# A change to a kernel

A Trainium2 kernel in raw Bass. Each change is traced through the code before it is run; then its result is given, and at the end why.

## The inputs

From the reference program:

~~~python
kernel_name = 'mk_gnn_ffn_d2_gnn_r8_4e29ac'
~~~

The reference program's inputs, by name, type and shape:

~~~text
x: float32 [1250, 512]
src: int32 [41250]
dst: int32 [41250]
edge_weight: float32 [41250]
L0_gnn_W: float32 [512, 512]
L0_ffn_ln1_g: float32 [512]
L0_ffn_ln1_b: float32 [512]
L0_ffn_wq: float32 [512, 512]
L0_ffn_wk: float32 [512, 512]
L0_ffn_wv: float32 [512, 512]
L0_ffn_wo: float32 [512, 512]
L0_ffn_ln2_g: float32 [512]
L0_ffn_ln2_b: float32 [512]
L0_ffn_wr: float32 [512, 64]
L0_ffn_w1: float32 [64, 512, 256]
L0_ffn_b1: float32 [64, 256]
L0_ffn_w2: float32 [64, 256, 512]
L0_ffn_b2: float32 [64, 512]
L1_gnn_W_l: float32 [512, 512]
L1_gnn_b_l: float32 [512]
L1_gnn_W_r: float32 [512, 512]
L1_gnn_gamma: float32 [512]
L1_gnn_beta: float32 [512]
L1_ffn_Wr: float32 [512, 8]
L1_ffn_W1: float32 [8, 512, 256]
L1_ffn_b1: float32 [8, 256]
L1_ffn_W2: float32 [8, 256, 512]
L1_ffn_b2: float32 [8, 512]
~~~

## The kernel

This version passes the check below. Parts that the changes do not touch are left out, as marked.

~~~python
from contextlib import ExitStack
import concourse.bass as bass
from concourse import mybir
F32 = mybir.dt.float32
BF16 = mybir.dt.bfloat16
F16 = mybir.dt.float16
I16 = mybir.dt.int16
U16 = mybir.dt.uint16
I32 = mybir.dt.int32
U32 = mybir.dt.uint32
ALU = mybir.AluOpType
ACT = mybir.ActivationFunctionType
AX = mybir.AxisListType
N = 1250
# ... lines 15 to 35 left out
TOP = 2
# ... lines 37 to 47 left out
PLACES = NT * 128
# ... lines 49 to 73 left out
def keep_busy(pe, T, bank, n):
    ones = T.ones_bf[:, 0:128]
    for _ in range(n):
        pe.matmul(T.ps[:, bank, :].rearrange("p (t e) -> p t e", t=4), ones, ones.unsqueeze(1).to_broadcast([P, 4, 128]),
                  start=True, stop=True)
def transpose_group(pe, T, rows, ready, S, use, g, first=0, banks=8):
# ... lines 80 to 93 left out
def copy_group(act, T, out, S, use, g, first=0, banks=8):
# ... lines 95 to 122 left out
def row_moments(dve, link, T, rows, t, var_ready):
    link(dve.bn_stats(T.stats[:], rows[:, t, :]))
    link(dve.bn_aggr(T.moments[:, t, :], T.stats[:]))
    dve.tensor_scalar(T.spread[:, t:t + 1], T.moments[:, t, 1:2], EPS, None, ALU.add).then_inc(var_ready, 1)
def row_roots(act, T, S, use, tiles):
    for t in tiles:
        act.wait_ge(S.rows_var, use * NT + t + 1)
        act.activation(T.std[:, t:t + 1], T.spread[:, t:t + 1], ACT.Sqrt).then_inc(S.rows_std, 1)
def normalize(dve, link, T, out, rows, t, gain=None, shift=None):
    link(dve.reciprocal(T.rstd[:, t:t + 1], T.std[:, t:t + 1]))
    if gain is None:
        return dve.tensor_scalar(out[:, t, :], rows[:, t, :], T.moments[:, t, 0:1], T.rstd[:, t:t + 1],
                                 ALU.subtract, ALU.mult)
    link(dve.scalar_tensor_tensor(out=out[:, t, :], in0=rows[:, t, :], scalar=T.moments[:, t, 0:1], in1=gain,
                                  op0=ALU.subtract, op1=ALU.mult))
    return dve.scalar_tensor_tensor(out=out[:, t, :], in0=out[:, t, :], scalar=T.rstd[:, t:t + 1], in1=shift,
                                    op0=ALU.mult, op1=ALU.add)
# ... lines 140 to 143 left out
def prepare_edges(dve, link, T, S):
# ... lines 145 to 147 left out
    link(dve.tensor_scalar(T.hi_f, T.src_f, float(P // 2), 1.0 / P, ALU.subtract, ALU.mult))
    link(dve.tensor_scalar(T.hi_f, T.hi_f, TO_WHOLE, None, ALU.add))
    link(dve.tensor_scalar(T.hi_f, T.hi_f, TO_WHOLE, None, ALU.subtract))
    dve.scalar_tensor_tensor(out=T.lo_row, in0=T.hi_f, scalar=-float(P), in1=T.src_f, op0=ALU.mult, op1=ALU.add)
# ... lines 152 to 154 left out
    dve.tensor_scalar(T.base_rows, T.ones[:NG, :], T.group_min, None, ALU.mult)
# ... lines 156 to 159 left out
def edge_columns(dve, link, T, S):
# ... lines 161 to 166 left out
    link(dve.scalar_tensor_tensor(out=T.hi_col, in0=T.hi_col, scalar=float(WD), in1=T.dst_col,
                                  op0=ALU.mult, op1=ALU.add))
# ... lines 169 to 176 left out
def graph_convolution(nc, T, S, A):
# ... lines 178 to 181 left out
    def visits(engine, name, body, before=None, after=None):
# ... lines 183 to 207 left out
    with nc.Block() as block:
# ... lines 209 to 273 left out
        def _(dve):
# ... lines 275 to 292 left out
            def next_cells(done):
                dve.wait_ge(S.pass_step, done + 1)
                dve.scalar_tensor_tensor(out=T.rel_col, in0=T.rel_col, scalar=float(WD - 1), in1=T.rel_col,
                                         op0=ALU.subtract, op1=ALU.mult).then_inc(S.pass_step, 1)
# ... lines 297 to 300 left out
            def begin_pass(r):
# ... lines 302 to 305 left out
                dve.scalar_tensor_tensor(out=T.cell_col, in0=T.rel_col, scalar=0.0, in1=T.cell_any,
                                         op0=ALU.is_le, op1=ALU.mult).then_inc(S.pass_step, 1)
# ... lines 308 to 370 left out
        def _(act):
# ... lines 372 to 432 left out
            for t in range(NT):
                for half in range(2):
                    act.wait_ge(S.xf_var, 2 * t + half + 1)
                    act.activation(T.std[:, t:t + 1], T.spread[:, t:t + 1], ACT.Sqrt).then_inc(S.xf_std, 1)
# ... lines 437 to 439 left out
        def _(pe):
# ... lines 441 to 464 left out
            keep_busy(pe, T, 7, 22)
            pe.wait_ge(S.ident_ready, 1)
            turn(0)
            keep_busy(pe, T, 7, 4)
# ... lines 469 to 511 left out
            for t in range(NT):
# ... lines 513 to 520 left out
                for g in groups_after(t):
                    if g == len(GROUPS) - 1:
                        pe.wait_ge(S.agg_used, NT - 1)
                        keep_busy(pe, T, (NT - 2) % 2, 14)
# ... lines 525 to 540 left out
def gates(dve, link, T):
    link(dve.tensor_scalar(T.gate[:, :, 0], T.gap[:], 1.0, None, ALU.add))
    link(dve.reciprocal(T.gate[:, :, 0], T.gate[:, :, 0]))
    link(dve.tensor_tensor(T.gate[:, :, 1], T.gate[:, :, 0], T.gap[:], ALU.mult))
# ... lines 545 to 566 left out
def positions(dve, link, T, experts):
    for j in range(TOP):
        for b in range(2):
            last = dve.tensor_tensor(T.picked[:, 5 * b:5 * b + 5, 0:experts], T.onehot[:, j, 5 * b:5 * b + 5, 0:experts],
                                     T.ps[:P, 2 + b, 0:5 * experts].rearrange("p (t e) -> p t e", t=5), ALU.mult)
        link(last)
        link(dve.tensor_reduce(T.position[:, :, j], T.picked[:, :, 0:experts], AX.X, ALU.add))
def gate_rows(dve, link, T, experts, ready):
    dve.tensor_tensor(T.picked[:, :, 0:experts], T.onehot[:, 0, :, 0:experts],
                      T.gate[:, :, 0].unsqueeze(2).to_broadcast([P, NT, experts]), ALU.mult)
    link(dve.tensor_tensor(T.gate_rows[:, :, 0:experts], T.onehot[:, 1, :, 0:experts],
                           T.gate[:, :, 1].unsqueeze(2).to_broadcast([P, NT, experts]), ALU.mult))
# ... lines 579 to 584 left out
def place_tiles_of(pool, T, place, columns, ready):
    for j in range(TOP):
        pool.tensor_tensor(T.place_columns[:, j, :, 1, :], place[:, j, :, 0:columns],
                           T.tile_iota[:].unsqueeze(2).to_broadcast([P, NT, columns]), ALU.mult).then_inc(ready, 1)
# ... lines 589 to 619 left out
def token_ids(dve, link, T, bank, rows, columns):
    link(dve.tensor_scalar(T.ids_low[:rows, 0:columns], T.ps[:rows, bank, 0:columns], float(EMPTY), None, ALU.add))
    return dve.scalar_tensor_tensor(out=T.ids[:rows, 0:columns], in0=T.ps[:rows, bank, columns:2 * columns], scalar=float(P),
                                    in1=T.ids_low[:rows, 0:columns], op0=ALU.mult, op1=ALU.add)
def choice_ids(dve, link, T, bank, choice_bank, rows, columns):
    place, low = T.place_ids[:rows, 0:columns], T.ps[:rows, bank, 0:columns]
    link(dve.tensor_scalar(place, low, float(NT), float(NOWHERE), ALU.mult, ALU.add))
    link(dve.tensor_tensor(place, T.ps[:rows, bank, columns:2 * columns], place, ALU.add))
    return dve.scalar_tensor_tensor(out=T.sids[:rows, 0:columns], in0=T.ps[:rows, choice_bank, 0:columns],
                                    scalar=float(PLACES), in1=place, op0=ALU.mult, op1=ALU.add)
# ... lines 630 to 645 left out
def projections(nc, T, S, A):
    with nc.Block() as block:
        @block.sync
        def _(sp):
            sp.dma_start(T.w_v, A.L0_ffn_wv.rearrange("(k p) n -> p k n", k=KD)).then_inc(S.wv_loaded, 16)
            feats = T.feats.rearrange("p k n -> p (k n)")
            for j in range(TOP):
                spare = A.y1[j * PLACES + NT * P:(j + 1) * PLACES].rearrange("(p t) d -> p (t d)", t=NT)
                for c0, c1 in ((0, KD * N), (KD * N, NT * D)):
                    sp.dma_start(spare[:, c0:c1], feats[0:128 - P, 0:c1 - c0]).then_inc(S.rows_filled, 16)
            for j in range(TOP):
                filled = A.y0[j * PLACES:(j + 1) * PLACES].rearrange("(p t) d -> p (t d)", t=NT)
# ... lines 658 to 710 left out
def attention(nc, T, S, A):
# ... lines 712 to 745 left out
    with nc.Block() as block:
# ... lines 747 to 753 left out
        def _(pe):
# ... lines 755 to 802 left out
            for n in range(len(steps) + 2):
                if kept(n):
                    scores(n)
                if n == 0:
                    keep_busy(pe, T, 6, 18)
# ... lines 808 to 846 left out
        def _(dve):
            link = Chain(dve, S.dve_chain, T.dve_at)
            def first_maximum(n):
# ... lines 850 to 854 left out
                dve.tensor_scalar(T.neg_max[:, slot:slot + 1], T.last_max[:, n % 2:n % 2 + 1], T.row_max[:, slot:slot + 1],
                                  -SCALE, ALU.max, ALU.mult).then_inc(S.max_ready, 1)
            def second_maximum(n):
# ... lines 858 to 860 left out
                dve.tensor_scalar(T.neg_max[:, slot:slot + 1], T.row_max[:, slot:slot + 1], -SCALE, None, ALU.mult)\
# ... lines 862 to 869 left out
            def output(n):
# ... lines 871 to 873 left out
                dve.tensor_tensor(T.ot[:, m, t * P:(t + 1) * P], T.ps[:, bank_of((VALUES, n)), 0:P], T.inverse_t[:, n % 2, :],
                                  ALU.mult).then_inc(S.dve_emptied, 1)
# ... lines 876 to 891 left out
def routed_layers(nc, T, T2, S, A):
    FK = F0 // 128
    PEEL, SLOTS, LAG = 4, 4, 6
# ... lines 895 to 935 left out
    with nc.Block() as block:
        @block.sync
        def _(sp):
# ... lines 939 to 946 left out
                sp.wait_ge(S.x2_rows, t0 + n)
                for p0, p1 in ((0, 120), (120, P)):
                    sp.dma_start(A.rows0.rearrange("(t p) d -> p t d", t=NT)[p0:p1, t0:t0 + n], T.rows_a[p0:p1, t0:t0 + n])\
                      .then_inc(S.rows_stored, 16)
            sp.wait_ge(S.rows_stored, 96)
            sp.wait_ge(S.table_made, TOP)
            for slot in range(SLOTS):
                sp.wait_ge(S.ex_loaded[slot], 16)
            for slot in range(EARLY, WS):
                load_expert(sp, T, S, A, slot, slot)
            with sp.Fori(0, E0 // WS - 1) as q:
                for slot in range(WS):
                    sp.wait_ge(S.ey_done, q * WS + (slot + 1))
                    load_expert(sp, T, S, A, q * WS + (slot + WS), slot)
            sp.dma_start(T.w_a, A.L1_gnn_W_l.rearrange("(m p) n -> p m n", m=KD)).then_inc(S.wl_loaded, 16)
            sp.dma_start(T.w_b, A.L1_gnn_W_r.rearrange("(m p) n -> p m n", m=KD)).then_inc(S.wl_loaded, 16)
            sp.dma_start(T.b2_rows, A.L0_ffn_b2).then_inc(S.b2_loaded, 16)
            for slot in range(SLOTS):
                sp.wait_ge(S.ey_stored[slot], 16 * E0 // SLOTS)
            for i in range(NT // 2):
                for j, rows in enumerate((T.all_a, T.all_c)):
                    sp.dma_start(rows[:, 2 * i:2 * i + 2],
                                 A.y0[j * PLACES:(j + 1) * PLACES].rearrange("(p t) d -> p t d", t=NT)[:, 2 * i:2 * i + 2])\
                      .then_inc(S.y_gathered[i], 16)
            sp.dma_start(T.w_r1, A.L1_ffn_Wr.rearrange("(k p) e -> p k e", k=KD)).then_inc(S.wr_loaded, 16)
            sp.wait_ge(S.sums_done, KD * 3)
            sp.dma_start(T.w1, A.L1_ffn_W1.rearrange("e (k p) f -> p e k f", k=KD)).then_inc(S.w12_loaded, 16)
            sp.dma_start(T.w2, A.L1_ffn_W2.rearrange("e (k p) n -> p e k n", k=F1 // 128)).then_inc(S.w12_loaded, 16)
            sp.wait_ge(S.conv_done, KD * 3)
            sp.dma_start(T.b1, A.L1_ffn_b1.rearrange("(o e) f -> o (e f)", o=1).to_broadcast([BR, E1 * F1]))\
              .then_inc(S.b11_loaded, 16)
            sp.dma_start(T.b2, A.L1_ffn_b2.rearrange("(o e) n -> o (e n)", o=1).to_broadcast([BR, E1 * D]))\
              .then_inc(S.b11_loaded, 16)
            for t0, n in GROUPS[:2]:
                sp.wait_ge(S.f_rows, t0 + n)
                for p0, p1 in ((0, 120), (120, P)):
                    sp.dma_start(A.rows1.rearrange("(p t) d -> p t d", t=NT)[p0:p1, t0:t0 + n], T.rows_b[p0:p1, t0:t0 + n])\
                      .then_inc(S.rows_stored, 16)
            sp.wait_ge(S.ry_last, 64)
            for i in range(NT // 2):
                for j, rows in enumerate((T.all_a, T.all_d)):
                    sp.dma_start(rows[:, 2 * i:2 * i + 2],
                                 A.y1[j * PLACES:(j + 1) * PLACES].rearrange("(p t) d -> p t d", t=NT)[:, 2 * i:2 * i + 2])\
                      .then_inc(S.y_gathered[i], 16)
        @block.gpsimd
        def _(pool):
            def gather(e):
                if e >= SLOTS:
                    pool.wait_ge(S.ex_turned, e - SLOTS + 1)
                pool.indirect_dma_start(T.ex[:CAP, e % SLOTS, :], None, A.rows0,
                                        bass.IndirectOffsetOnAxis(ap=T.ids[:CAP, e:e + 1], axis=0),
                                        bounds_check=N - 1, oob_is_err=False).then_inc(S.ex_loaded[e % SLOTS], 16)
            def scatter(e):
                pool.wait_ge(S.ey_copied, e + 1)
                pool.indirect_dma_start(A.y0, bass.IndirectOffsetOnAxis(ap=T.sids[:CAP, e:e + 1], axis=0),
                                        T.ey[:CAP, e % SLOTS, :], None,
                                        bounds_check=TOP * PLACES - 1, oob_is_err=False).then_inc(S.ey_stored[e % SLOTS], 16)
            for t in range(NT):
                pool.wait_ge(S.wo_used, t + 1)
                pool.tensor_tensor(T.x[:, t, :], T.x[:, t, :], T.rows_b[:, t, :], ALU.add)
            pool.wait_ge(S.chosen, 2)
            place_tiles_of(pool, T, T.onehot, E0, S.placed)
            pool.wait_ge(S.ids_ready, 1)
            pool.wait_ge(S.rows_stored, 96)
            for e in range(E0 + LAG):
                if e < E0:
                    gather(e)
                if e >= LAG:
                    scatter(e - LAG)
            def token_column(q, r):
                pool.tensor_copy(T.ex_ids[:, r % 4:r % 4 + 1], T.ids[:, bass.ds(q * 4 + r, 1)]).then_inc(S.rx_ids_ready, 1)
            def place_column(q, r, c):
                pool.tensor_copy(T.ey_ids[:, c:c + 1], T2.sids[:, bass.ds(q * 4 + r, 1)]).then_inc(S.rx_ids_ready, 1)
            def block_gather(q, r):
                pool.indirect_dma_start(T.rx[:, r % 4, :], None, A.rows1,
                                        bass.IndirectOffsetOnAxis(ap=T.ex_ids[:, r % 4:r % 4 + 1], axis=0),
                                        bounds_check=N - 1, oob_is_err=False).then_inc(S.rx_loaded[r % 4], 16)
            def block_scatter(q, r, stored):
                if r + 1 < 8:
                    wait_count(pool, S.ry_stored[(r + 1) % 4], q, 16, 16 * ((r + 1) // 4))
                pool.wait_ge(S.ry_copied, q * 4 + (r + 1))
                place_column(q, r + 1, (r + 1) % 4 if r + 1 < 8 else 4)
                pool.indirect_dma_start(A.y1, bass.IndirectOffsetOnAxis(ap=T.ey_ids[:, r % 4:r % 4 + 1], axis=0),
                                        T.ry[:, r % 4, :], None, bounds_check=TOP * PLACES - 1, oob_is_err=False)\
                    .then_inc(stored, 16)
            def block_turn(q, r):
                wait_count(pool, S.rx_turned, q, 4, r - 2)
                pool.wait_ge(S.rx_ids_ready, q * 8 + (r + 1 if r < 4 else 2 * r - 3))
                token_column(q, r + 1)
                block_gather(q, r)
                if not isinstance(q, int) or r >= 4:
                    block_scatter(q, r - 4, S.ry_stored[r % 4])
            for t in range(NT):
                pool.wait_ge(S.conv_copied, t + 1)
                pool.tensor_tensor(T.x[:, t, :], T.x[:, t, :], T.rows_b[:, t, :], ALU.add).then_inc(S.conv_added, 1)
            pool.wait_ge(S.f_rows, NT)
            pool.dma_start(A.rows1.rearrange("(p t) d -> p t d", t=NT)[:, NT - 2:], T.rows_b[:, NT - 2:]).then_inc(S.tail_stored, 16)
            pool.wait_ge(S.ids_ready, 2)
            pool.wait_ge(S.table_made, 2 * TOP)
            token_column(0, 0)
            pool.wait_ge(S.rows_stored, 160)
            pool.wait_ge(S.tail_stored, 16)
            for r in range(4):
                block_turn(0, r)
            pool.wait_ge(S.blocks_ready, 1)
            loops = loops_of(pool)
            with pool.Fori(0, loops) as q:
                for r in range(4, 8):
                    block_turn(q, r)
            for r in range(4, 8):
                block_turn(loops, r)
            for r in range(8, 12):
                pool.wait_ge(S.rx_ids_ready, loops * 8 + (r + 5))
                block_scatter(loops, r - 4, S.ry_last)
        @block.tensor
        def _(pe):
            def turn(q, r):
                wait_count(pe, S.ex_loaded[r % SLOTS], q, 16 * WS // SLOTS, 16 * (r // SLOTS + 1))
                wait_count(pe, S.ex_turned_copied, q, WS, r - 1)
                for k in range(KD):
                    last = pe.transpose(T.ps[:, r % 2, k * CAP:(k + 1) * CAP], T.ex[:CAP, r % SLOTS, k * 128:(k + 1) * 128],
                                        T.ident[:CAP, :CAP])
                last.then_inc(S.ex_turned, 1)
            def hidden(q, r):
                wait_count(pe, S.ex_turned_copied, q, WS, r + 1)
                wait_count(pe, S.ew_loaded[r % WS], q, 32, 32 * (r // WS + 1))
                wait_count(pe, S.eh_ready, q, WS, r - 1)
                for f in range(FK):
                    for k in range(KD):
                        last = pe.matmul(T.ps[:, 2 + r % 2, f * CAP:(f + 1) * CAP],
                                         T.ew1[r % WS][:, k, f * 128:(f + 1) * 128], T.ex_t[:, r % 2, k, :],
                                         start=(k == 0), stop=(k == KD - 1))
                last.then_inc(S.eh_done, 1)
            def output(q, r):
                wait_count(pe, S.eh_ready, q, WS, r + 1)
                wait_count(pe, S.ey_copied, q, WS, r - 1)
                for f in range(FK):
                    last = pe.matmul(T.ps[:CAP, 4 + r % 2, :], T.eh[:, r % 2, f, :], T.ew2[r % WS][:, f, :],
                                     start=(f == 0), stop=(f == FK - 1))
                last.then_inc(S.ey_done, 1)
            def step(q, r):
                hidden(q, r)
                if not is_last(q, r):
                    turn(q, r + 1)
                if not isinstance(q, int) or WS * q + r > 0:
                    output(q, r - 1)
            def logits(g):
                pe.wait_ge(S.tiles_copied, turns_before(1) + (g + 1) * KD)
                if g == 0:
                    pe.wait_ge(S.wr_loaded, 16)
                for t in tiles_of(g):
                    for k in range(KD):
                        last = pe.matmul(logits_of(t), T.router_feats[:, k, t * P:(t + 1) * P], T.w_r[:, k, :],
                                         start=(k == 0), stop=(k == KD - 1))
                last.then_inc(S.logits_done, 1)
            pe.wait_ge(S.wo_loaded, 16)
            for t in range(NT):
                if t >= 2:
                    pe.wait_ge(S.wo_used, t - 1)
                for k in range(KD):
                    last = pe.matmul(T.ps[:P, t % 2, :], T.ot[:, k, t * P:(t + 1) * P], T.w_b[:, k, :],
                                     start=(k == 0), stop=(k == KD - 1))
                last.then_inc(S.wo_done, 1)
                for g in groups_after(t - 1):
                    logits(g)
                if t < NT - 1:
                    for g in groups_after(t):
                        transpose_group(pe, T, T.rows_a, S.x2_rows, S, 1, g, 2, 4)
            transpose_group(pe, T, T.rows_a, S.x2_rows, S, 1, 1, 2, 4)
            keep_busy(pe, T, 0, 4)
            logits(1)
            transpose_group(pe, T, T.rows_a, S.x2_rows, S, 1, 2, 2, 4)
            keep_busy(pe, T, 0, 4)
# ... lines 1120 to 1126 left out
            keep_busy(pe, T, 0, 20)
# ... lines 1128 to 1131 left out
            keep_busy(pe, T, 0, 8)
# ... lines 1133 to 1137 left out
            keep_busy(pe, T, 0, 6)
# ... lines 1139 to 1190 left out
                    last = sum_of(j, k)
                    if turns:
                        transpose_one(pe, T, T.rows_a, S, 2, *turns.pop(0), 2, 2)
                last.then_inc(S.sums_done, 1)
            for m in range(KD):
                for c, (c0, n) in enumerate(CHUNKS):
                    j = 3 * m + c
                    if j < 8:
                        pe.wait_ge(S.means_ready, min(j + 9, KD * 3) if j < 4 else j + 1)
                    else:
                        pe.wait_ge(S.conv_relu, j - 7)
                    for k in range(KD):
                        pe.matmul(T.ps[:, bank_of(j), 0:n], T.wl_t[:, 1, k, m * 128:(m + 1) * 128],
                                  T.feats[:, k, c0:c0 + n], start=(k == 0), stop=False)
                    if j == 0:
                        pe.wait_ge(S.means_ready, KD * 3)
                    for k in range(KD):
                        last = pe.matmul(T.ps[:, bank_of(j), 0:n], T.wl_t[:, 0, k, m * 128:(m + 1) * 128],
                                         T.means[:, k, c0:c0 + n], start=False, stop=(k == KD - 1))
                    last.then_inc(S.conv_done, 1)
            def block_turn(q, r):
                wait_count(pe, S.rx_loaded[r % SLOTS1], q, 16, 16 * (r // SLOTS1 + 1))
                wait_count(pe, S.rx_copied, q, 4, r - 1)
                for k in range(KD):
                    last = pe.transpose(T.ps[:, r % 2, k * BR:(k + 1) * BR], T.rx[:, r % SLOTS1, k * 128:(k + 1) * 128], T.ident[:])
                last.then_inc(S.rx_turned, 1)
            def block_hidden(q, r):
                e = expert_of(pe, q, r)
                wait_count(pe, S.rx_copied, q, 4, r + 1)
                wait_count(pe, S.rh_summed, q, 4, r - 1)
                for k in range(KD):
                    last = pe.matmul(T.ps[:, 2 + r % 2, 0:F1], T.rx_t[:, r % 2, k, :],
                                     T.w1[:, bass.ds(e, 1), k, :].rearrange("p o f -> p (o f)"),
                                     start=(k == 0), stop=(k == KD - 1))
                last.then_inc(S.rh_done, 1)
            def turn_hidden(q, r):
                wait_count(pe, S.rh_ready, q, 4, r + 1)
                wait_count(pe, S.rh_copied, q, 4, r - 1)
                for f in range(FK1):
                    last = pe.transpose(T.ps[:, 4 + r % 2, f * BR:(f + 1) * BR], T.rh[:, r % 2, f * 128:(f + 1) * 128], T.ident[:])
                last.then_inc(S.rh_turned, 1)
            def block_output(q, r):
                e = expert_of(pe, q, r)
                wait_count(pe, S.rh_copied, q, 4, r + 1)
                wait_count(pe, S.ry_copied, q, 4, r - 1)
                for f in range(FK1):
                    last = pe.matmul(T.ps[:, 6 + r % 2, :], T.rh_t[:, r % 2, f, :],
                                     T.w2[:, bass.ds(e, 1), f, :].rearrange("p o n -> p (o n)"),
                                     start=(f == 0), stop=(f == FK1 - 1))
                last.then_inc(S.ry_done, 1)
            def block_step(q, r, last=False):
                if not is_first(q, r):
                    turn_hidden(q, r - 1)
                block_hidden(q, r)
                if not last:
                    block_turn(q, r + 1)
                if not is_first(q, r):
                    block_output(q, r - 1)
            def logits_in(i):
                pe.wait_ge(S.f_copied, (i + 1) * KD // 2)
                pe.wait_ge(S.tiles_copied, turns_before(3) + (i + 1) * KD // 2)
                for t in (2 * i, 2 * i + 1):
                    for k in range(KD):
                        last = pe.matmul(second_logits(t), T.feats[:, k, t * P:(t + 1) * P], T.w_r1[:, k, :],
                                         start=(k == 0), stop=(k == KD - 1))
                last.then_inc(S.logits_done, 1)
            def conv_rows_of(t, parts):
                for m in parts:
                    last = pe.transpose(T.ps[:P, t % 3, m * 128:(m + 1) * 128], T.conv[:, m, t * P:(t + 1) * P], T.ident[:])
                return last
            pe.wait_ge(S.conv_relu, KD * 3)
            pe.wait_ge(S.conv_normed, KD - 1)
            for t in range(3):
                conv_rows_of(t, range(KD - 1))
            keep_busy(pe, T, 7, 12)
            pe.wait_ge(S.conv_normed, KD)
            pe.wait_ge(S.wr_loaded, 32)
            for t in range(NT):
                if t == 4:
                    pe.wait_ge(S.conv_normed, KD + 1)
                if t >= 3:
                    pe.wait_ge(S.conv_copied, t - 2)
                conv_rows_of(t, range(KD) if t >= 3 else (KD - 1,)).then_inc(S.conv_turned, 1)
            pe.wait_ge(S.conv_copied, NT - 1)
            keep_busy(pe, T, 1, 4)
            for i in range(NT // 2):
                transpose_pair(pe, T, S, i)
                if i == NT // 2 - 1:
                    pe.wait_ge(S.conv_copied, NT)
                else:
                    keep_busy(pe, T, 1, 3)
                logits_in(i)
            pe.wait_ge(S.chosen, 3)
            for t in range(SPLIT):
                pe.matmul(T.ps[:, 1, 0:E1], T.ones_bf[:, 0:BR], T2.onehot[:, TOP, t, 0:E1], start=(t == 0), stop=False)
            count_in_parts(pe, T2, E1, SPLIT, 2, S.chosen, S.counted)
            for t in range(SPLIT, NT):
                last = pe.matmul(T.ps[:, 1, 0:E1], T.ones_bf[:, 0:BR], T2.onehot[:, TOP, t, 0:E1], start=False, stop=(t == NT - 1))
            last.then_inc(S.counted, 1)
            keep_busy(pe, T, 0, 24)
            pe.wait_ge(S.partitions_placed, TOP + 1)
            pe.wait_ge(S.placed, 1 + TOP + 1)
            make_numbers(pe, T2, 7, 0, NT // 2)
            pe.wait_ge(S.placed, 1 + TOP + 2)
            make_numbers(pe, T2, 7, NT // 2, NT).then_inc(S.table_made, 1)
            make_choices(pe, T2, 3, BR, T2.place, NB).then_inc(S.table_made, 1)
            keep_busy(pe, T, 0, 24)
            pe.wait_ge(S.w12_loaded, 32)
            block_turn(0, 0)
            pe.wait_ge(S.blocks_ready, 1)
            end = blocks(pe, block_step)
            turn_hidden(*end)
            block_output(*end)
        @block.scalar
        def _(act):
            for t in range(NT):
                row_roots(act, T, S, 1, [t])
                for g in groups_after(t):
                    if g < len(GROUPS) - 1:
                        copy_group(act, T, T.router_feats, S, 1, g, 2, 4)
            act.preload_act_table(ACT.Exp)
            copy_group(act, T, T.router_feats, S, 1, len(GROUPS) - 1, 2, 4)
            act.wait_ge(S.gap_ready, 1)
            act.activation(T.gap[:], T.gap[:], ACT.Exp).then_inc(S.gap_exp, 1)
            act.wait_ge(S.chosen, 2)
            place_partitions(act, T, T.onehot, E0, S.partitions_placed)
            act.wait_ge(S.columns_turned, 1)
            act.activation(T.feature[:], T.ps[:, 4, FK * E0:FK * E0 + 3 * KD].rearrange("p (i m) -> p i m", m=KD), ACT.Copy)
            act.activation(T.eb1, T.ps[:, 4, 0:FK * E0].rearrange("p (f e) -> p f e", f=FK), ACT.Copy).then_inc(S.eb1_ready, 1)
            act.preload_act_table(ACT.Gelu_apprx_tanh)
            act.wait_ge(S.gates_turned, 1)
            for b in range(3):
                n = min(4, NT - 4 * b)
                act.activation(T.gates_t[:, 4 * b * P:(4 * b + n) * P], T.ps[:E0, 4 + b, 0:n * P], ACT.Copy)
            act.wait_ge(S.eb1_ready, 1)
            def step(q, r):
                wait_count(act, S.eh_done, q, WS, r + 1)
                wait_count(act, S.ey_done, q, WS, r - 1)
                for f in range(FK):
                    last = act.activation(T.eh[:, r % 2, f, :], T.ps[:, 2 + r % 2, f * CAP:(f + 1) * CAP],
                                          ACT.Gelu_apprx_tanh, bias=T.eb1[:, f, bass.ds(q * WS + r, 1)])
                last.then_inc(S.eh_ready, 1)
            experts(act, step)
            banks = (6, 7, 0, 1, 2, 3, 4, 5)
            for i in range(2):
                for k in range(KD):
                    act.wait_ge(S.wl_turned, KD * i + k + 1)
                    act.activation(T.wl_t[:, i, k, :], T.ps[:, banks[KD * i + k], :], ACT.Copy).then_inc(S.wl_copied, 1)
            def counts(t):
                act.activation(T.ct_f[:, t], T.ct[:, t], ACT.Copy).then_inc(S.ct_ready, 1)
            for t in range(2):
                gate_matrices(act, T, t, S.moe_done, S.diagonals_ready)
            counts(0)
            for t in range(NT):
                if t + 1 < NT:
                    counts(t + 1)
                row_roots(act, T, S, 2, [t])
                if t + 2 < NT:
                    gate_matrices(act, T, t + 2, S.moe_done, S.diagonals_ready)
            for g in range(len(GROUPS)):
                copy_group(act, T, T.feats, S, 2, g, 2, 2)
            for m in range(KD):
                for c, (c0, n) in enumerate(CHUNKS):
                    j = 3 * m + c
                    act.wait_ge(S.conv_done, j + 1)
                    act.activation(T.conv[:, m, c0:c0 + n], T.ps[:, bank_of(j), 0:n], ACT.Relu, bias=T.feature[:, 0, m:m + 1])\
                       .then_inc(S.conv_relu, 1)
                act.wait_ge(S.bn_var, m + 1)
# ... lines 1359 to 1379 left out
            def scaled(t):
                act.wait_ge(S.shifts_ready, t + 1)
                act.activation(T.rows_b[:, t, :], T.x[:, t, :], ACT.Identity, bias=T.spread[:, t:t + 1], scale=T.rstd[:, t:t + 1])\
# ... lines 1383 to 1412 left out
        def _(dve):
# ... lines 1414 to 1443 left out
            dve.wait_ge(S.logits_done, 2)
            choose_of(dve, link, T, E0, 0, SPLIT, logits_of, S.chosen)
            dve.wait_ge(S.logits_done, 3)
            choose_of(dve, link, T, E0, SPLIT, NT, logits_of, S.chosen)
            dve.tensor_tensor(T.gap[:], T.top[:, :, 1], T.top[:, :, 0], ALU.subtract).then_inc(S.gap_ready, 1)
            dve.wait_ge(S.counted, 1)
            positions(dve, link, T, E0)
            place_in_rows(dve, T, CAP, T.position, S.placed)
            keep = T.keep
            link(dve.tensor_scalar(keep[:], T.position[:], float(CAP), None, ALU.is_lt))
            dve.wait_ge(S.gap_exp, 1)
            gates(dve, link, T)
            link(dve.tensor_tensor(T.gate[:], T.gate[:], keep[:], ALU.mult))
            dve.wait_ge(S.table_made, 1)
            token_ids(dve, link, T, 7, CAP, E0).then_inc(S.ids_ready, 1)
            gate_rows(dve, link, T, E0, S.gates_ready)
            dve.wait_ge(S.table_made, 2)
            link(choice_ids(dve, link, T, 7, 1, CAP, E0))
            turned(0, 0)
            experts(dve, step)
            output(LOOPS, (E0 - 1) - WS * LOOPS)
            for t in range(NT):
                dve.wait_ge(S.bias_done, t + 1)
                dve.tensor_tensor(T.x[:, t, :], T.ps[:P, 6 + t % 2, :], T.x[:, t, :], ALU.add).then_inc(S.bias_added, 1)
            dve.wait_ge(S.bias_added, NT)
            def add(t):
                dve.wait_ge(S.moe_done, t + 1)
                dve.tensor_tensor(T.x[:, t, :], T.ps[:P, t % 2, :], T.x[:, t, :], ALU.add).then_inc(S.moe_added, 1)
                dve.wait_ge(S.moe_added, t + 1)
                row_moments(dve, link, T, T.x, t, S.rows_var)
            def normalized(t):
                dve.wait_ge(S.rows_std, 2 * NT + t + 1)
                normalize(dve, link, T, T.rows_a, T.x, t).then_inc(S.conv_rows, 1)
            for t in range(NT):
                add(t)
                if t > 0:
                    normalized(t - 1)
            normalized(NT - 1)
            for m in range(KD):
                for c, (c0, n) in enumerate(CHUNKS):
                    j = 3 * m + c
                    dve.wait_ge(S.sums_done, j + 1)
                    dve.tensor_tensor(T.means[:, m, c0:c0 + n], T.ps[:, bank_of(j), 0:n], T.rdeg[:, c0:c0 + n], ALU.mult)\
                       .then_inc(S.means_ready, 1)
            for m in range(KD):
                for c, (c0, n) in enumerate(CHUNKS):
                    dve.wait_ge(S.conv_relu, 3 * m + c + 1)
                    last = dve.bn_stats(T.bn_parts[:, m, c, :], T.conv[:, m, c0:c0 + n])
                link(last)
                mean, scale, shift = T.bn_moments[:, m, 0:1], T.bn_scale[:, m:m + 1], T.bn_shift[:, m:m + 1]
                link(dve.bn_aggr(T.bn_moments[:, m, :], T.bn_parts[:, m].rearrange("p c s -> p (c s)")))
                dve.tensor_scalar(T.bn_std[:, m:m + 1], T.bn_moments[:, m, 1:2], EPS, None, ALU.add).then_inc(S.bn_var, 1)
                dve.wait_ge(S.bn_root, m + 1)
                link(dve.reciprocal(scale, T.bn_std[:, m:m + 1]))
                link(dve.tensor_tensor(scale, scale, T.feature[:, 1, m:m + 1], ALU.mult))
                link(dve.tensor_tensor(shift, mean, scale, ALU.mult))
                dve.tensor_tensor(shift, T.feature[:, 2, m:m + 1], shift, ALU.subtract).then_inc(S.bn_ready, 1)
            def block_turned(q, r):
                wait_count(dve, S.rx_turned, q, 4, r + 1)
                wait_count(dve, S.rh_done, q, 4, r - 1)
                dve.tensor_copy(T.rx_t[:, r % 2], T.ps[:, r % 2, :].rearrange("p (k c) -> p k c", k=KD)).then_inc(S.rx_copied, 1)
            def block_hidden(q, r):
                e = expert_of(dve, q, r)
                wait_count(dve, S.rh_done, q, 4, r + 1)
                wait_count(dve, S.rh_ready, q, 4, r - 1)
                dve.tensor_tensor(T.rh_sum[:, r % 2, :], T.ps[:, 2 + r % 2, 0:F1],
                                  T.b1_of[:, bass.ds(e, 1), :].rearrange("p o f -> p (o f)"), ALU.add).then_inc(S.rh_summed, 1)
            def block_output(q, r):
                e = expert_of(dve, q, r)
                wait_count(dve, S.ry_done, q, 4, r + 1)
                wait_count(dve, S.ry_stored[r % SLOTS1], q, 16, 16 * (r // SLOTS1))
                dve.tensor_tensor(T.ry[:, r % SLOTS1, :], T.ps[:, 6 + r % 2, :],
                                  T.b2_of[:, bass.ds(e, 1), :].rearrange("p o n -> p (o n)"), ALU.add).then_inc(S.ry_copied, 1)
            def block_step(q, r, last=False):
                block_hidden(q, r)
                if not last:
                    block_turned(q, r + 1)
                if not is_first(q, r):
                    block_output(q, r - 1)
            def shift_of(t):
                mean, rstd = T.moments[:, t, 0:1], T.rstd[:, t:t + 1]
                dve.wait_ge(S.rows_std, 3 * NT + t + 1)
                link(dve.reciprocal(rstd, T.std[:, t:t + 1]))
                dve.scalar_tensor_tensor(out=T.spread[:, t:t + 1], in0=mean, scalar=-1.0, in1=rstd, op0=ALU.mult, op1=ALU.mult)\
                   .then_inc(S.shifts_ready, 1)
            for t in range(NT):
                dve.wait_ge(S.conv_added, t + 1)
                row_moments(dve, link, T, T.x, t, S.rows_var)
                if t > 0:
                    shift_of(t - 1)
                if t in (4, 6, 8):
                    copy_pair_low(dve, T, S, (t - 4) // 2)
            shift_of(NT - 1)
            for i in (3, 4):
                copy_pair_low(dve, T, S, i)
            one, other = T.expert_iota[:, 0:E1].unsqueeze(1), T.expert_iota[:, 0:E1].unsqueeze(2)
            link(dve.scalar_tensor_tensor(out=T2.place_number, in0=T.part_number[:].to_broadcast([P, NT]), scalar=float(NT),
                                          in1=T.tile_iota[:], op0=ALU.mult, op1=ALU.add))
            link(dve.tensor_scalar(T2.place_number, T2.place_number, float(NOWHERE - N), None, ALU.add))
            dve.memset(T2.sids[:, NB:], 0)
            dve.tensor_tensor(T2.lower, one.to_broadcast([P, E1, E1]), other.to_broadcast([P, E1, E1]), ALU.is_lt)
            dve.wait_ge(S.logits_done, 7)
            choose_of(dve, link, T2, E1, 0, SPLIT, second_logits, S.chosen)
            dve.wait_ge(S.logits_done, 8)
            choose_of(dve, link, T2, E1, SPLIT, NT, second_logits, S.chosen)
            dve.tensor_tensor(T.gap[:], T.top[:, :, 1], T.top[:, :, 0], ALU.subtract).then_inc(S.gap_ready, 1)
            dve.wait_ge(S.counted, 3)
            totals, first = T.totals[:P], T.first_block[:P, 0:E1]
            link(dve.tensor_tensor(T2.below, T.row_starts[:P].unsqueeze(1).to_broadcast([P, E1, BLOCKS]),
                                   T.ps[:P, 1, 0:E1].unsqueeze(2).to_broadcast([P, E1, BLOCKS]), ALU.is_lt))
            link(dve.tensor_reduce(totals, T2.below, AX.X, ALU.add))
            link(dve.tensor_tensor(T2.fewer, T2.lower, totals.unsqueeze(1).to_broadcast([P, E1, E1]), ALU.mult))
            link(dve.tensor_reduce(first, T2.fewer, AX.X, ALU.add))
            for b in range(2):
                last = dve.scalar_tensor_tensor(out=T2.slots[:, 5 * b:5 * b + 5, :], in0=first.unsqueeze(1).to_broadcast([P, 5, E1]),
                                                scalar=float(BR), in1=T.ps[:P, 2 + b, 0:5 * E1].rearrange("p (t e) -> p t e", t=5),
                                                op0=ALU.mult, op1=ALU.add)
            link(last)
            for j in range(TOP):
                last = dve.tensor_tensor(T2.slot_of[:, j], T2.onehot[:, j, :, 0:E1], T2.slots, ALU.mult)
            link(last)
            for j in range(TOP):
                last = dve.tensor_reduce(T.position[:, :, j], T2.slot_of[:, j], AX.X, ALU.add)
            link(last)
            within, row = T.keep, T.scratch
            link(dve.tensor_scalar(within[:], T.position[:], (BR - 1) / 2, 1.0 / BR, ALU.subtract, ALU.mult))
            link(dve.tensor_scalar(within[:], within[:], TO_WHOLE, None, ALU.add))
            link(dve.tensor_scalar(within[:], within[:], TO_WHOLE, None, ALU.subtract))
            for j in range(TOP):
                last = dve.tensor_tensor(T2.place[:, j], T.block_iota[:P].unsqueeze(1).to_broadcast([P, NT, NB]),
                                         within[:, :, j].unsqueeze(2).to_broadcast([P, NT, NB]), ALU.is_equal)
            last.then_inc(S.blocks_placed, 1)
            link(dve.scalar_tensor_tensor(out=row[:], in0=within[:], scalar=-float(BR), in1=T.position[:],
                                          op0=ALU.mult, op1=ALU.add))
            for t in (0, NT // 2):
                rows_placed(dve, T2, row, t, t + NT // 2, S.placed)
            dve.wait_ge(S.gap_exp, 2)
            gates(dve, link, T)
            dve.wait_ge(S.table_made, 1 + TOP)
            dve.tensor_scalar(T.ids[:, 0:NB], T.ps[:BR, 7, 0:NB], float(N), None, ALU.add).then_inc(S.ids_ready, 1)
            low, place = T.ids_low[:, 0:NB], T2.place_ids[:, 0:NB]
            link(dve.tensor_scalar(low, T.ps[:BR, 7, 0:NB], float(N), None, ALU.add))
            link(dve.tensor_scalar(place, low, float(N), float(TOP * PLACES), ALU.is_ge, ALU.mult))
            link(dve.tensor_tensor(place, place, low, ALU.add))
            dve.wait_ge(S.table_made, 2 * TOP)
            link(dve.scalar_tensor_tensor(out=T2.sids[:, 0:NB], in0=T.ps[:BR, 3, 0:NB], scalar=float(PLACES), in1=place,
                                          op0=ALU.mult, op1=ALU.add))
            dve.tensor_copy(T.ey_ids[:, 0:1], T2.sids[:, 0:1])
            last_block = T.first_block[:P, E1:E1 + 1]
            link(dve.tensor_tensor(last_block, T.first_block[:P, E1 - 1:E1], totals[:, E1 - 1:E1], ALU.add))
            dve.tensor_tensor(T2.begun, T.block_iota[:P].rearrange("p (f b) -> p f b", b=4)[:, :, 0],
                              last_block.to_broadcast([P, NB // 4]), ALU.is_lt)
            link(dve.tensor_tensor(T2.ended, T.block_iota[:P].unsqueeze(2).to_broadcast([P, NB, E1]),
                                   T.first_block[:P, 1:E1 + 1].unsqueeze(1).to_broadcast([P, NB, E1]), ALU.is_ge))
            dve.tensor_reduce(totals[:, 0:1], T2.begun, AX.X, ALU.add)
            link(dve.tensor_reduce(T.block_expert_f[:P], T2.ended, AX.X, ALU.add))
            dve.tensor_scalar(T.loops[0:1, 0:1], totals[0:1, 0:1], 2.0, None, ALU.subtract)
            dve.tensor_scalar(T.block_expert[:P], T.block_expert_f[:P], float(E1 - 1), None, ALU.min).then_inc(S.blocks_ready, 1)
            dve.wait_ge(S.blocks_ready, 1)
            dve.wait_ge(S.b11_loaded, 32)
            block_turned(0, 0)
            end = blocks(dve, block_step)
            block_output(*end)
            rows = (T.rows_a, T.rows_d)
            for t in range(NT):
                dve.wait_ge(S.y_gathered[t // 2], 64)
                link(dve.scalar_tensor_tensor(out=T.x[:, t, :], in0=rows[0][:, t, :], scalar=T.gate[:, t, 0:1],
                                              in1=T.x[:, t, :], op0=ALU.mult, op1=ALU.add))
                dve.scalar_tensor_tensor(out=T.x[:, t, :], in0=rows[1][:, t, :], scalar=T.gate[:, t, 1:2],
                                         in1=T.x[:, t, :], op0=ALU.mult, op1=ALU.add).then_inc(S.out_ready, 1)
def semaphores_by_name(semaphores):
    S = Named()
    S.tiles_copied, S.tiles_turned = semaphores("tiles_copied tiles_turned")
    S.const_pool, S.edges_loaded, S.ident_ready = semaphores("const_pool edges_loaded ident_ready")
    S.x_loaded = semaphores(" ".join(f"x_loaded{i}" for i in range(NT // 2)))
    S.starts_ready, S.sums_cleared = semaphores("starts_ready sums_cleared")
    S.wq_loaded, S.affine_loaded = semaphores("wq_loaded affine_loaded")
    S.w0_loaded = semaphores(" ".join(f"w0_loaded{i}" for i in range(2)))
    S.prep_done, S.prep_transposed, S.columns_ready = semaphores("prep_done prep_transposed columns_ready")
    S.dve_chain, S.rows_var, S.rows_std = semaphores("dve_chain rows_var rows_std")
    S.z_rows, S.z_done, S.z_copied = semaphores("z_rows z_done z_copied")
    S.at_added, S.ct_added, S.pass_step = semaphores("at_added ct_added pass_step")
    S.counts_done, S.weighted_ready, S.sources_ready = semaphores("counts_done weighted_ready sources_ready")
    [S.pool_sources] = semaphores("pool_sources")
    S.products_done, S.cells_ready, S.weights_copied = semaphores("products_done cells_ready weights_copied")
    S.ew_loaded = semaphores(" ".join(f"ew_loaded{i}" for i in range(WS)))
    S.wk_loaded, S.agg_used, S.agg_done = semaphores("wk_loaded agg_used agg_done")
    S.attn_rows, S.xf_var, S.xf_std = semaphores("attn_rows xf_var xf_std")
    S.wv_loaded, S.rows_filled, S.partial_degrees = semaphores("wv_loaded rows_filled partial_degrees")
    S.degrees_done, S.proj_copied, S.proj_done = semaphores("degrees_done proj_copied proj_done")
    S.wo_loaded, S.exp_done, S.scores_done = semaphores("wo_loaded exp_done scores_done")
    S.pads_ready, S.bank_filled, S.act_emptied = semaphores("pads_ready bank_filled act_emptied")
    S.dve_emptied, S.v_copied = semaphores("dve_emptied v_copied")
    S.v_done, S.max_ready, S.inverse_ready = semaphores("v_done max_ready inverse_ready")
    S.wr_loaded, S.wo_used, S.wo_done = semaphores("wr_loaded wo_used wo_done")
    S.x2_rows, S.logits_done, S.chosen = semaphores("x2_rows logits_done chosen")
    S.counted, S.placed, S.table_made = semaphores("counted placed table_made")
    S.gates_ready, S.gates_turned = semaphores("gates_ready gates_turned")
    [S.gap_ready] = semaphores("gap_ready")
    S.gap_exp, S.rows_stored = semaphores("gap_exp rows_stored")
    [S.ids_ready] = semaphores("ids_ready")
    S.columns_loaded, S.ey_done, S.wl_loaded = semaphores("columns_loaded ey_done wl_loaded")
    S.b2_loaded, S.ex_turned = semaphores("b2_loaded ex_turned")
    S.ex_turned_copied, S.eh_ready, S.eh_done = semaphores("ex_turned_copied eh_ready eh_done")
    S.ey_copied, S.columns_turned, S.eb1_ready = semaphores("ey_copied columns_turned eb1_ready")
    S.wl_turned, S.wl_copied, S.moe_added = semaphores("wl_turned wl_copied moe_added")
    S.diagonals_ready, S.moe_done, S.conv_rows = semaphores("diagonals_ready moe_done conv_rows")
    S.ct_ready, S.means_ready, S.sums_done = semaphores("ct_ready means_ready sums_done")
    S.conv_relu, S.conv_done, S.conv_normed = semaphores("conv_relu conv_done conv_normed")
    S.conv_added, S.conv_turned, S.conv_copied = semaphores("conv_added conv_turned conv_copied")
    S.shifts_ready, S.f_copied = semaphores("shifts_ready f_copied")
    S.bn_var, S.bn_root = semaphores("bn_var bn_root")
    [S.bn_ready] = semaphores("bn_ready")
    S.ex_loaded = semaphores(" ".join(f"ex_loaded{i}" for i in range(4)))
    S.ey_stored = semaphores(" ".join(f"ey_stored{i}" for i in range(4)))
    S.bias_done, S.bias_added = semaphores("bias_done bias_added")
    S.y_gathered = semaphores(" ".join(f"y_gathered{i}" for i in range(NT // 2)))
    [S.w12_loaded] = semaphores("w12_loaded")
    S.b11_loaded, S.f_rows = semaphores("b11_loaded f_rows")
    S.rx_ids_ready, S.rx_turned = semaphores("rx_ids_ready rx_turned")
    S.rx_copied, S.rh_summed, S.rh_done = semaphores("rx_copied rh_summed rh_done")
    S.rh_ready, S.rh_copied, S.rh_turned = semaphores("rh_ready rh_copied rh_turned")
    S.ry_copied, S.ry_done, S.ry_last = semaphores("ry_copied ry_done ry_last")
    S.blocks_ready, S.out_ready = semaphores("blocks_ready out_ready")
    S.out_stored, S.tail_stored = semaphores("out_stored tail_stored")
    [S.ones_bf_ready] = semaphores("ones_bf_ready")
    S.partitions_placed, S.blocks_placed = semaphores("partitions_placed blocks_placed")
    S.rx_loaded = semaphores(" ".join(f"rx_loaded{i}" for i in range(4)))
    S.ry_stored = semaphores(" ".join(f"ry_stored{i}" for i in range(4)))
    return S
def program(nc, A):
    with ExitStack() as stack:
# ... lines 1676 to 1679 left out
        S = semaphores_by_name(semaphores)
        A.rows0 = nc.dram_tensor("rows0", [N, D], F32).ap()
        A.y0 = nc.dram_tensor("y0", [TOP * PLACES, D], F32).ap()
        A.rows1 = nc.dram_tensor("rows1", [N, D], F32).ap()
        A.y1 = nc.dram_tensor("y1", [TOP * PLACES, D], F32).ap()
        T = Named()
        T.dve_at = [0]
        T.ps = stack.enter_context(nc.psum_tensor("ps", [128, 8, 512], F32))
        T.x = sbuf("x", [P, NT, D])
        T.ident = sbuf("ident", [128, 128])
        T.before = sbuf("before", [P, P], BF16)
        T.ones_bf = sbuf("ones_bf", [P, 128], BF16)
        T.ones = sbuf("ones", [128, 128])
        T.expert_iota = sbuf("expert_iota", [P, E0])
        T.block_iota = sbuf("block_iota", [BR, NB])
        T.row_starts = sbuf("row_starts", [BR, BLOCKS])
        T.part_number = sbuf("part_number", [P, 1])
        T.tile_iota = sbuf("tile_iota", [P, NT])
        T.ids_low = sbuf("ids_low", [128, E0])
        T.ids = sbuf("ids", [128, E0], I32)
# ... lines 1700 to 1702 left out
        T.spread, T.std, T.rstd, T.gap = (sbuf(n, [P, NT]) for n in ("spread", "std", "rstd", "gap"))
# ... lines 1704 to 1832 left out
        T.ry = r5[:, 0:4 * D].rearrange("p (s d) -> p s d", s=4)
# ... lines 1834 to 1859 left out
~~~

## The check

Each version is built for the chip and then run in the instruction-level simulator with its race detector on. The run must end, and the outputs must be finite and agree with the reference within bounds. A version can fail by a data race, a semaphore race, a deadlock, NaN or inf, wrong values, a read of memory that it has not written, or a refusal by the build. The simulator fills memory that was never written with NaN and refuses most reads of bytes that still belong to an earlier tile.

## Change 1, to the kernel above

~~~diff
--- before.py
+++ after.py
@@ -1027,7 +1027,7 @@
                 pool.wait_ge(S.ry_copied, q * 4 + (r + 1))
                 place_column(q, r + 1, (r + 1) % 4 if r + 1 < 8 else 4)
                 pool.indirect_dma_start(A.y1, bass.IndirectOffsetOnAxis(ap=T.ey_ids[:, r % 4:r % 4 + 1], axis=0),
-                                        T.ry[:, r % 4, :], None, bounds_check=TOP * PLACES - 1, oob_is_err=False)\
+                                        T.ry[:, r % 4, :], None, bounds_check=TOP * PLACES - 1, oob_is_err=False, compute_op=ALU.add)\
                     .then_inc(stored, 16)
             def block_turn(q, r):
                 wait_count(pool, S.rx_turned, q, 4, r - 2)
~~~

### Trace

1. The diff has one hunk, in `block_scatter` on the gpsimd queue. It adds `compute_op=ALU.add` to the indirect DMA from `T.ry[:, r % 4, :]` into `A.y1`, at rows named by `T.ey_ids[:, r % 4:r % 4 + 1]`. No index, bound, semaphore, shape or slot changes. What changes is the access to `A.y1`: a plain store becomes a read, an add and a store.

2. Legality. Is an accumulating DMA allowed from this queue? The Trainium skill's DMA page ties accumulation during DMA to descriptors generated by GpSimd, and this instruction is issued by `pool`. `A.y1` is declared `[TOP * PLACES, D], F32`. `T.ry` is a view whose base is in left-out lines, but `sbuf` tiles default to a form used beside F32, and the later loads of `A.y1` are plain copies on SP, where a cast is not allowed. No cast is therefore implied. Whether the builder accepts the keyword is not shown, but nothing printed contradicts it.

3. Who writes `A.y1` before the scatter reads it? `A.y1 = nc.dram_tensor("y1", [TOP * PLACES, D], F32).ap()` has no input kind, so it begins as memory never written. In `projections` the printed filler is `spare = A.y1[j * PLACES + NT * P:(j + 1) * PLACES]`. N = 1250, `rearrange("(t p) d -> p t d", t=NT)` and the five pairs of tiles give NT = 10 and P = 125. PLACES = 1280. The filler covers rows 1250..1279 for j = 0 and rows 2530..2559 for j = 1. The two column ranges (0, KD * N) and (KD * N, NT * D) complete those rows. The next loop fills `A.y0[j * PLACES:(j + 1) * PLACES]` in whole, but that is the other tensor.

4. Which rows does the scatter name? `T2.place_number` is part_number * NT + tile_iota, shifted by `NOWHERE - N`; `T2.sids` is choice * PLACES plus place. The gather side is `A.y1[...].rearrange("(p t) d -> p t d", t=NT)`, so token (p, t) lies at row 10p + t. For p = 0, t = 0 that is row 0; for p = 62, t = 5 row 625; for p = 124, t = 9 row 1249. With j = 1 the same rows move up by 1280, to 1280..2529. None of these lies in the filled ranges 1250..1279 or 2530..2559. Empty slots get `place` raised by TOP * PLACES = 2560, over the bound 2559, and are dropped with `oob_is_err=False`.

5. Loop by hand. In `block_turn(0, r)` for r = 0..3, q is an int and r < 4, so no scatter is issued. The first is in `block_turn(q, 4)`: `block_scatter(q, 0, S.ry_stored[0])` waits for `S.ry_copied` at q * 4 + 1, then adds `T.ry[:, 0, :]` to token rows of `A.y1`. Those rows hold the simulator's NaN fill, and NaN plus a finite number is NaN. A middle trip, r = 6, does the same from slot 2. The last four, r = 8..11 in the closing loop, use `block_scatter(loops, r - 4, S.ry_last)` and raise `S.ry_last` to 64, on fresh rows.

6. Do two scatters meet on one row, so that addition itself loses data? Each token and choice has one place, with choices 1280 rows apart, so indices are distinct inside one DMA and between DMAs. The skill's warning about accumulates in flight over the same bytes therefore finds no shared bytes among these scatters. The slot waits on `S.ry_stored` still guard `T.ry`. A race is not what the added read creates here.

7. Does the NaN reach an output? SP waits `S.ry_last` at 64 and loads the `A.y1` rows into `T.all_a` and `T.all_d`. DVE computes `T.x[:, t, :]` from `rows[0][:, t, :]` times `T.gate[:, t, 0:1]` plus `T.x`, then the second choice likewise. A gate multiplies NaN to NaN, and `out_ready` follows. Could a left-out line 659 to 710 fill the token rows of `A.y1`? The printed filler is limited to spare rows, and the plain store needed no more.

8. Weighing: the certain fault is the accumulate on unwritten token rows, met at the first scatter on every schedule. The forecast is NaN on the way into `T.x` and the output; a report as a read of unwritten memory is the near alternative, a race less likely.

Verdict before the run: it produces NaN or inf (chance of passing: 4 in 100).

### Result

The version produced NaN or inf.

~~~text
NonfiniteError: y1 has 128000 nan elements, 97.65625%
~~~

## Trying a fix

Steps 3 to 5 and 7 found this fault: `y1` token rows are never written before the accumulate. The count fits one SP load of two tiles: 128 * 2 * 512 = 131072 elements, of which 125 * 2 * 512 = 128000 are NaN, 97.65625%. A repair must zero those rows before the first scatter, on a semaphore already allocated.

~~~diff
--- before.py
+++ after.py
@@ -654,4 +654,11 @@
                 for c0, c1 in ((0, KD * N), (KD * N, NT * D)):
                     sp.dma_start(spare[:, c0:c1], feats[0:128 - P, 0:c1 - c0]).then_inc(S.rows_filled, 16)
+            sp.wait_ge(S.ident_ready, 1)
+            for j in range(TOP):
+                cleared = A.y1[j * PLACES:(j + 1) * PLACES].rearrange("(p t) d -> p (t d)", t=NT).rearrange("p (c d) -> p c d", d=64)
+                for p0, p1, z0 in ((0, 64, 64), (64, 112, 0), (112, P, 0)):
+                    sp.dma_start(cleared[p0:p1],
+                                 T.ident[p0:p1, z0:z0 + 64].unsqueeze(1).to_broadcast([p1 - p0, NT * D // 64, 64]))\
+                      .then_inc(S.w12_loaded, 16)
             for j in range(TOP):
                 filled = A.y0[j * PLACES:(j + 1) * PLACES].rearrange("(p t) d -> p (t d)", t=NT)
@@ -1047,4 +1054,5 @@
             pool.wait_ge(S.rows_stored, 160)
             pool.wait_ge(S.tail_stored, 16)
+            pool.wait_ge(S.w12_loaded, 128)
             for r in range(4):
                 block_turn(0, r)
@@ -1296,5 +1304,5 @@
             make_choices(pe, T2, 3, BR, T2.place, NB).then_inc(S.table_made, 1)
             keep_busy(pe, T, 0, 24)
-            pe.wait_ge(S.w12_loaded, 32)
+            pe.wait_ge(S.w12_loaded, 128)
             block_turn(0, 0)
             pe.wait_ge(S.blocks_ready, 1)
~~~

Six DMAs copy zeros from off-diagonal blocks of `T.ident` into token rows 0 to 1249 and 1280 to 2529 of `A.y1`. They and the two weight loads raise `w12_loaded` to 128, and the Pool and tensor queues both wait for that full count, so no increment goes uncounted. The risks are a refused broadcast source in SBUF, a left-out wait on `w12_loaded`, and a race report on the accumulates that the NaN may have hidden. A pass is more likely. Chance of passing: 77 in 100.

The patched version passed the check.

The run confirms that clearing the token rows before the scatters is enough, with `compute_op=ALU.add` kept; it was not run on a chip. This cures the fault. That `T.ident` holds zeros off its diagonal, and that no left-out line waits on `w12_loaded`, were guesses. The Pool wait also covers the weight loads and stands before the first gathers, which touch no `A.y1` row. No printed place needs the same mend.

## Why change 1 failed

The rule that decides comes from the Trainium skill's DMA page: an accumulate reads its destination and writes it later. By the check, memory that was never written holds NaN. Before the change the plain store wrote each token row without reading it, and that protected SP's later loads. On a chip (not run) the sums of the failing version would start from whatever HBM held, since no printed line there clears those rows.

The trace in hindsight. The forecast was right. Step 3 decided it: the prefill of `A.y1` covers only the spare rows.

Step 8 holds: the fault is met at the first scatter, where the NaN arises. The report most likely comes later, at one of SP's loads into `T.all_a` or `T.all_d` after `S.ry_last`. The run most likely stopped there, so the path into `T.x` and the output that steps 7 and 8 forecast was not reached.

Step 2's account of the `T.ry` dtype was a guess from left-out lines; the result shows that the build accepted the keyword, and the pass of the patched version shows that the accumulate gives right values. Step 4's rows rested on `NOWHERE`, whose value is not printed; the size of the report fits its rows 0 to 1249. The first result also settles step 7's doubt about left-out lines: none fills the token rows of the reported load. Step 6 is in keeping with the pass, in which the accumulates ran with no race reported.

To carry over. When a plain DMA store becomes an accumulate, check, row by row, that every destination row already holds the value to be added to, and that the accumulate waits for the write that put it there, because a prefill may cover only the rows that the store skipped.
